# A change to a kernel

A Trainium2 kernel in raw Bass. Each change is traced through the code before it is run; then its result is given, and at the end why.

## The inputs

From the reference program:

~~~python
kernel_name = 'mk_recurrent_d1_jaxref_r8_f4af7a'
~~~

The reference program's inputs, by name, type and shape:

~~~text
L0_attn_x: float32 [4, 256, 512]
L0_attn_wq: float32 [512, 4096]
L0_attn_wk: float32 [512, 1024]
L0_attn_wv: float32 [512, 1024]
L0_attn_wo: float32 [4096, 512]
L0_ffn_w1: int32 [5504, 64]
L0_ffn_s1: float32 [11008]
L0_ffn_w2: int32 [5504, 64]
L0_ffn_s2: float32 [11008]
L0_ffn_w3: int32 [5504, 64]
L0_ffn_s3: float32 [11008]
~~~

## The kernel

This version passes the check below.

~~~python
from contextlib import ExitStack
import numpy as np
import concourse.bass as bass
from concourse import mybir
B, SEQ, D = 4, 256, 512
HD, NQ, NKV = 128, 32, 8
GH = NQ // NKV
HALF = HD // 2
F = 1376
GROUP = 64
P = 128
TOK = B * SEQ
NT = TOK // P
DT = D // P
IT = 512
FT = -(-F // P)
FR = F - (FT - 1) * P
PK = D // 2
R2 = F * D // 2 // GROUP // P
EPS = 1e-5
SM = float(HD) ** -0.5
NEG = -3.0e38
RING = 5
CHUNKS = 6 + GH
ALL_W = CHUNKS * NKV
C_COS, C_SIN, C_MASK, C_ID, C_W = 0, SEQ, 2 * SEQ, 2 * SEQ + 3 * P, 2 * SEQ + 4 * P
def build(nc, x, wq, wk, wv, wo, w1, s1, w2, s2, w3, s3, const, out):
    f32, f32r, i32 = mybir.dt.float32, mybir.dt.float32r, mybir.dt.int32
    ALU, ACT = mybir.AluOpType, mybir.ActivationFunctionType
    x_v = x.rearrange("b (t p) d -> p (b t) d", p=P)
    out_v = out.rearrange("b (t p) d -> p (b t) d", p=P)
    wq_v = wq.rearrange("(t p) n -> p t n", p=P)
    wk_v = wk.rearrange("(t p) n -> p t n", p=P)
    wv_v = wv.rearrange("(t p) n -> p t n", p=P)
    w13_v = [w.rearrange("(h r) c -> h (r c)", r=PK // GROUP) for w in (w1, w3)]
    s13_v = [s.rearrange("(h g) -> h g", g=D // GROUP) for s in (s1, s3)]
    w2_v = w2.rearrange("(p r) c -> p (r c)", r=R2)
    s2_v = s2.rearrange("(p g) -> p g", g=2 * R2)
    ctx = ExitStack()
    with ctx:
        def sb(name, shape, dt, at=ctx):
            return at.enter_context(nc.sbuf_tensor(name, shape, dt))
        def sem(name):
            return ctx.enter_context(nc.semaphore(name))
        gate = sb("gate", [P, NT, D], f32)
        cst = sb("cst", [P, C_W], f32)
        cos, sin = cst[:, C_COS:C_COS + SEQ], cst[:, C_SIN:C_SIN + SEQ]
        mask, ident = cst[:, C_MASK:C_MASK + 3 * P], cst[:, C_ID:C_ID + P]
        raw = sb("raw", [P, RING, D], f32)
        xh = sb("xh", [P, DT, TOK], f32r)
        xl = sb("xl", [P, DT, TOK], f32r)
        main = ctx.enter_context(ExitStack())
        ffn = ctx.enter_context(ExitStack())
        packed = sb("packed", [P, 4, 2, PK], i32, ffn)
        s13 = sb("s13", [P, FT, 2, D // GROUP], f32, ffn)
        nib = sb("nib", [P, 2, 2 * PK], i32, ffn)
        W13 = sb("W13", [P, 2, 2, D], f32, ffn)
        W13h = sb("W13h", [P, 2, 2, DT, P], f32r, ffn)
        W13l = sb("W13l", [P, 2, 2, DT, P], f32r, ffn)
        act_h = sb("act_h", [P, 2, IT], f32, ffn)
        NR2 = 11
        packed2 = sb("packed2", [P, 2, NR2 * GROUP], i32, ffn)
        nib2 = sb("nib2", [P, 2, NR2 * GROUP], i32, ffn)
        s2s = sb("s2s", [P, 2 * R2], f32, ffn)
        W2h = sb("W2h", [P, FT, D], f32r, ffn)
        W2l = sb("W2l", [P, FT, D], f32r, ffn)
        stat = sb("stat", [P, NT, 6], f32, ffn)
        mv = sb("mv", [P, NT, 2], f32, ffn)
        std = sb("std", [P, 4, NT], f32, ffn)
        early = ffn.enter_context(ExitStack())
        xn = sb("xn", [P, NT, D], f32, early)
        W2n = sb("W2n", [P, R2, 2, GROUP], f32, early)
        early.close()
        hid_hl = sb("hid_hl", [P, 2, 2, 2, TOK], f32r, ffn)
        hh = [hid_hl[:, s // 2, 0, s % 2, :] for s in range(4)]
        hl = [hid_hl[:, s // 2, 1, s % 2, :] for s in range(4)]
        ffn.close()
        wih = sb("wih", [P, 6, DT, P], f32r, main)
        wil = sb("wil", [P, 6, DT, P], f32r, main)
        woh = sb("woh", [P, GH, D], f32r, main)
        wol = sb("wol", [P, GH, D], f32r, main)
        q = sb("q", [P, 2, GH, IT], f32, main)
        k = sb("k", [P, 2, IT], f32, main)
        vT = sb("vT", [P, IT], f32, main)
        vh = sb("vh", [P, 2, IT // P, HD], f32r, main)
        vl = sb("vl", [P, 2, IT // P, HD], f32r, main)
        swap = sb("swap", [P, 2, IT], f32, main)
        probs = sb("probs", [P, 2 * GH, 3 * P], f32, main)
        mx = sb("mx", [P, 2 * GH, 2], f32, main)
        pace = sb("pace", [P, 2], f32, main)
        nmx = sb("nmx", [P, 2 * GH, 2], f32, main)
        rsum = sb("rsum", [P, 2 * GH, 2], f32, main)
        rinv = sb("rinv", [P, 2 * GH, 2], f32, main)
        ph = sb("ph", [P, 3, GH * P], f32r, main)
        pl = sb("pl", [P, 3, GH * P], f32r, main)
        oh = sb("oh", [P, 4, GH, P], f32r, main)
        ol = sb("ol", [P, 4, GH, P], f32r, main)
        acc = sb("acc", [P, NT, D], f32, main)
        bank = [ctx.enter_context(nc.psum_tensor(f"bank{i}", [P, 512], f32)) for i in range(8)]
        S_B, PJ_B, T_B, O_B = bank[0:2], bank[2:4], bank[4:6], bank[6:8]
        const_in, s13_in, s2_in, out_done = sem("const_in"), sem("s13_in"), sem("s2_in"), sem("out_done")
        x_in = [sem(f"x_in{i}") for i in range(4)]
        w13_in = [sem(f"w13_in{i}") for i in range(4)]
        w2_in = [sem(f"w2_in{i}") for i in range(2)]
        raw_in = [sem(f"raw_in{i}") for i in range(RING)]
        zeroed, stats_done, mv_done, ln_small, std_done = (
            sem("zeroed"), sem("stats_done"), sem("mv_done"), sem("ln_small"), sem("std_done"))
        xn_done, xT_ps, xh_done, xl_done = sem("xn_done"), sem("xT_ps"), sem("xh_done"), sem("xl_done")
        nib_done, W13_done, W13_ps, W13h_done, W13l_done = (
            sem("nib_done"), sem("W13_done"), sem("W13_ps"), sem("W13h_done"), sem("W13l_done"))
        nib2_done, W2_done, W2_ps, W2h_done = sem("nib2_done"), sem("W2_done"), sem("W2_ps"), sem("W2h_done")
        ab_ps, silu_done, h_done, hh_done, hl_done = (
            sem("ab_ps"), sem("silu_done"), sem("h_done"), sem("hh_done"), sem("hl_done"))
        ffn_ps, ffn_read, gate_done = sem("ffn_ps"), sem("ffn_read"), sem("gate_done")
        scores_ps, masked, nmax_done, exp_done, rinv_done, probs_done = (
            sem("scores_ps"), sem("masked"), sem("nmax_done"), sem("exp_done"), sem("rinv_done"),
            sem("probs_done"))
        proj_ps, cos_done, swapped, sin_done, rope_done = (
            sem("proj_ps"), sem("cos_done"), sem("swapped"), sem("sin_done"), sem("rope_done"))
        vT_done, v_ps, vh_done, vl_done = sem("vT_done"), sem("v_ps"), sem("vh_done"), sem("vl_done")
        pT_ps, ph_done, pl_done = sem("pT_ps"), sem("ph_done"), sem("pl_done")
        o_ps, oh_done, ol_done = sem("o_ps"), sem("oh_done"), sem("ol_done")
        y_ps, acc_done = sem("y_ps"), sem("acc_done")
        wh_done, wl_done = sem("wh_done"), sem("wl_done")
        gated, final = sem("gated"), sem("final")
        def wait(eng, s, value):
            if isinstance(value, int) and value <= 0:
                return
            eng.wait_ge(s, value)
        def cnt(per, g, bp, c):
            return 2 * per * g + (per * bp + c)
        def spread(ap, *sizes):
            return ap.to_broadcast(list(sizes))
        block = ctx.enter_context(nc.Block())
        def wo_chunk(g, h):
            return CHUNKS * g + (6 + h)
        def in_chunk(g, c):
            return CHUNKS * g + c
        @block.sync
        def _(sp):
            for i in range(4):
                sp.dma_start(xn[:, 2 * i:2 * i + 2, :], x_v[:, 2 * i:2 * i + 2, :]).then_inc(x_in[i], 16)
                if i == 0:
                    sp.dma_start(cst[:, :], const).then_inc(const_in, 16)
            def load13(t):
                rows = P if t < FT - 1 else FR
                wait(sp, nib_done, t - 3)
                for m in range(2):
                    sp.dma_start(packed[0:rows, t % 4, m, :], w13_v[m][t * P:t * P + rows, :]) \
                        .then_inc(w13_in[t % 4], 16)
            sp.wait_ge(zeroed, 3)
            for m in range(2):
                sp.dma_start(s13[:, 0:FT - 1, m, :],
                             s13_v[m][0:(FT - 1) * P, :].rearrange("(t p) g -> p t g", p=P)).then_inc(s13_in, 16)
                sp.dma_start(s13[0:FR, FT - 1, m, :], s13_v[m][(FT - 1) * P:F, :]).then_inc(s13_in, 16)
            load13(0)
            load13(1)
            sp.dma_start(s2s[:, :], s2_v).then_inc(s2_in, 16)
            for i in range(4):
                r0, r1 = NR2 * i, min(NR2 * i + NR2, R2)
                wait(sp, nib2_done, i - 1)
                sp.dma_start(packed2[:, i % 2, 0:(r1 - r0) * GROUP],
                             w2_v[:, r0 * GROUP:r1 * GROUP]).then_inc(w2_in[i % 2], 16)
                if i < 2:
                    load13(2 + i)
            for t in range(4, FT):
                load13(t)
            def load_in(w, g, c):
                src = (wk_v, wv_v)[c][:, :, bass.ds(g * HD, HD)] if c < 2 else \
                    wq_v[:, :, bass.ds(g * (GH * HD) + (c - 2) * HD, HD)]
                s = w if isinstance(w, int) else c + CHUNKS
                sp.dma_start(raw[:, s % RING, :].rearrange("p (t n) -> p t n", t=DT), src) \
                    .then_inc(raw_in[s % RING], 16)
            for c in range(6):
                wait(sp, wl_done, c - RING + 1)
                load_in(c, 0, c)
            def group_loads(g, last):
                for h in range(GH):
                    wait(sp, wl_done, wo_chunk(g, h) - RING + 1)
                    sp.dma_start(raw[:, (6 + h) % RING, :], wo[bass.ds(g * (GH * HD) + h * HD, HD), :]) \
                        .then_inc(raw_in[(6 + h) % RING], 16)
                if not last:
                    for c in range(6):
                        wait(sp, wl_done, in_chunk(g + 1, c) - RING + 1)
                        load_in(None, g + 1, c)
            group_loads(0, False)
            with sp.Fori(1, NKV - 1) as g:
                group_loads(g, False)
            group_loads(NKV - 1, True)
            for t in range(NT + RING):
                if t < NT:
                    if t < RING:
                        sp.wait_ge(wl_done, ALL_W + t - RING + 1)
                    else:
                        sp.wait_ge(final, t - RING + 1)
                    sp.dma_start(raw[:, (ALL_W + t) % RING, :], x_v[:, t, :]).then_inc(raw_in[(ALL_W + t) % RING], 16)
                if t >= RING:
                    sp.wait_ge(final, t - RING + 1)
                    sp.dma_start(out_v[:, t - RING, :], gate[:, t - RING, :]).then_inc(out_done, 16)
            sp.wait_ge(out_done, 16 * NT)
        @block.gpsimd
        def _(pool):
            def hid_lo(t, s4):
                for half in range(2):
                    pool.wait_ge(hh_done, 2 * t + (half + 1))
                    cols = slice(half * IT, half * IT + IT)
                    nc.gpsimd.tensor_tensor(hl[s4][:, cols], act_h[:, half, :], hh[s4][:, cols].bitcast(f32),
                                            ALU.subtract).then_inc(hl_done, 1)
            for t in range(2):
                hid_lo(t, t)
            with pool.Fori(0, 2) as v:
                for j in range(4):
                    hid_lo(4 * v + (2 + j), (2 + j) % 4)
            hid_lo(FT - 1, (FT - 1) % 4)
            def w_lo(w, slot, hi, lo):
                pool.wait_ge(wh_done, w + 1)
                nc.gpsimd.tensor_tensor(lo, raw[:, slot, :], hi.bitcast(f32), ALU.subtract).then_inc(wl_done, 1)
            def flat(ap):
                return ap.rearrange("p t n -> p (t n)")
            def lo_in(g, c):
                w_lo(in_chunk(g, c), c % RING, flat(wih[:, c]), flat(wil[:, c]))
            def lo_wo(g, h):
                w_lo(wo_chunk(g, h), (6 + h) % RING, woh[:, h, :], wol[:, h, :])
            def sin_part(g, bp, c):
                s = (5 * bp + c) % 2
                pool.wait_ge(swapped, cnt(5, g, bp, c + 1))
                v = swap[:, s, :].rearrange("p (b n) -> p b n", b=2)
                nc.gpsimd.tensor_tensor(v, v, spread(sin.unsqueeze(1), P, 2, SEQ), ALU.mult).then_inc(sin_done, 1)
            pool.wait_ge(gate_done, 1)
            for c in range(6):
                lo_in(0, c)
            for c in range(5):
                sin_part(0, 0, c)
            def step(g, bp, last):
                ng, nbp = (g, 1) if bp == 0 else (g + 1, 0)
                more = not (last and bp == 1)
                w = bp == 0
                nxt = w and not last
                if more:
                    sin_part(ng, nbp, 0)
                if w:
                    lo_wo(g, 0)
                    lo_wo(g, 1)
                if more:
                    sin_part(ng, nbp, 1)
                if w:
                    lo_wo(g, 2)
                    lo_wo(g, 3)
                if nxt:
                    lo_in(g + 1, 0)
                    lo_in(g + 1, 1)
                if more:
                    sin_part(ng, nbp, 2)
                    sin_part(ng, nbp, 3)
                if nxt:
                    lo_in(g + 1, 2)
                    lo_in(g + 1, 3)
                if more:
                    sin_part(ng, nbp, 4)
                if nxt:
                    lo_in(g + 1, 4)
                    lo_in(g + 1, 5)
            def group(g, last=False):
                step(g, 0, last)
                step(g, 1, last)
            group(0)
            with pool.Fori(1, NKV - 1) as g:
                group(g)
            group(NKV - 1, True)
        @block.scalar
        def _(act):
            act.wait_ge(ln_small, 1)
            nc.scalar.activation(std[:, 1, :], std[:, 0, :], ACT.Sqrt).then_inc(std_done, 1)
            for i in range(NT):
                act.wait_ge(xT_ps, i + 1)
                nc.scalar.activation(xh[:, :, i * P:(i + 1) * P],
                                     bank[i % 4][:, :].rearrange("p (t n) -> p t n", t=DT),
                                     ACT.Copy).then_inc(xh_done, 1)
            def w13_hi(t, s2_):
                for m in range(2):
                    act.wait_ge(W13_ps, 2 * t + (m + 1))
                    wait(act, ab_ps, 4 * t - 4)
                    nc.scalar.activation(W13h[:, s2_, m].rearrange("p t n -> p (t n)"), bank[m][:, :],
                                         ACT.Copy).then_inc(W13h_done, 1)
            def hidden(t, u, s4):
                for half in range(2):
                    act.wait_ge(ab_ps, 4 * t + (2 * half + 1))
                    wait(act, hl_done, 2 * t + (half - 1))
                    nc.scalar.activation(act_h[:, half, :], bank[2 + 2 * half][:, :], ACT.Silu) \
                        .then_inc(silu_done, 1)
                for half in range(2):
                    act.wait_ge(h_done, 2 * t + (half + 1))
                    wait(act, ffn_ps, 8 * u - 8)
                    nc.scalar.activation(hh[s4][:, half * IT:half * IT + IT], act_h[:, half, :],
                                         ACT.Copy).then_inc(hh_done, 1)
            def w2_hi(t):
                act.wait_ge(W2_ps, t + 1)
                nc.scalar.activation(W2h[:, t, :].rearrange("h (p j) -> h j p", j=4)[0:(P if t < FT - 1 else FR)],
                                     bank[6 + t % 2][0:(P if t < FT - 1 else FR), :]
                                     .rearrange("h (j p) -> h j p", j=4), ACT.Copy).then_inc(W2h_done, 1)
            w13_hi(0, 0)
            w13_hi(1, 1)
            hidden(0, 0, 0)
            for t in range(6):
                w2_hi(t)
            w13_hi(2, 0)
            hidden(1, 0, 1)
            for t in range(6, FT):
                w2_hi(t)
            with act.Fori(0, 2) as v:
                for j in range(4):
                    w13_hi(4 * v + (3 + j), (3 + j) % 2)
                    hidden(4 * v + (2 + j), 2 * v + (1 + j // 2), (2 + j) % 4)
            hidden(FT - 1, FT // 2, (FT - 1) % 4)
            act.wait_ge(ffn_read, FT + 6 * NT)
            for i in range(2):
                nc.scalar.activation(gate[:, 4 * i:4 * i + 4, :], gate[:, 4 * i:4 * i + 4, :], ACT.Silu) \
                    .then_inc(gate_done, 1)
            def w_hi(slot, use, hi):
                act.wait_ge(raw_in[slot], 16 * use)
                nc.scalar.activation(hi, raw[:, slot, :], ACT.Copy).then_inc(wh_done, 1)
            def hi_in(g, c):
                wait(act, proj_ps, cnt(6, g, -1, c + 1))
                w_hi(c % RING, 2 * g + (c // RING + 1), wih[:, c].rearrange("p t n -> p (t n)"))
            def hi_wo(g, h):
                wait(act, y_ps, 8 * g)
                w_hi((6 + h) % RING, 2 * g + ((6 + h) // RING + 1), woh[:, h, :])
            def halves(g, bp, c):
                a = 5 * bp + c
                act.wait_ge(proj_ps, cnt(6, g, bp, (c + 2 if c else 1)))
                wait(act, rope_done, cnt(5, g, bp, c - 1))
                src = PJ_B[(c + 1 if c else 0) % 2]
                nc.scalar.activation(swap[0:HALF, a % 2, :], src[HALF:P, :], ACT.Copy)
                nc.scalar.activation(swap[HALF:P, a % 2, :], src[0:HALF, :], ACT.Copy).then_inc(swapped, 1)
            def v_out(g, bp):
                act.wait_ge(proj_ps, cnt(6, g, bp, 2))
                wait(act, v_ps, cnt(1, g, bp, 0))
                nc.scalar.activation(vT[:, :], PJ_B[1][:, :], ACT.Copy).then_inc(vT_done, 1)
            def v_hi(g, bp, t_bank):
                act.wait_ge(v_ps, cnt(1, g, bp, 1))
                wait(act, o_ps, cnt(4, g, bp, -4))
                nc.scalar.activation(vh[:, bp].rearrange("p t n -> p (t n)"), t_bank[:, :],
                                     ACT.Copy).then_inc(vh_done, 1)
            def exps(g, bp, b, h):
                s = 4 * b + h
                act.wait_ge(nmax_done, cnt(8, g, bp, s + 1))
                for i, (c0, c1) in enumerate(((0, P), (P, 3 * P))):
                    e = nc.scalar.activation(probs[:, s, c0:c1], probs[:, s, c0:c1], ACT.Exp,
                                             bias=nmx[:, s, i:i + 1], scale=SM, accum_out=rsum[:, s, i:i + 1])
                e.then_inc(exp_done, 1)
            def p_hi(g, bp, b, r):
                j = 4 * b + r
                act.wait_ge(pT_ps, cnt(6, g, bp, 3 * b + r + 1))
                wait(act, o_ps, cnt(4, g, bp, 2 * b))
                nc.scalar.activation(ph[:, r, :], T_B[(7 * bp + j) % 2][:, :], ACT.Copy).then_inc(ph_done, 1)
            def o_hi(g, bp, j):
                act.wait_ge(o_ps, cnt(4, g, bp, j + 1))
                wait(act, y_ps, cnt(4, g, bp, j - 3))
                nc.scalar.activation(oh[:, j].rearrange("p h n -> p (h n)"), O_B[j % 2][:, :],
                                     ACT.Copy).then_inc(oh_done, 1)
            for c in range(6):
                hi_in(0, c)
            halves(0, 0, 0)
            v_out(0, 0)
            halves(0, 0, 1)
            v_hi(0, 0, T_B[1])
            for c in range(2, 5):
                halves(0, 0, c)
            def step(g, bp, last):
                ng, nbp = (g, 1) if bp == 0 else (g + 1, 0)
                more = not (last and bp == 1)
                w = bp == 0
                nxt = w and not last
                for h in range(GH):
                    exps(g, bp, 0, h)
                if more:
                    halves(ng, nbp, 0)
                    v_out(ng, nbp)
                if w:
                    hi_wo(g, 0)
                    hi_wo(g, 1)
                for r in range(3):
                    p_hi(g, bp, 0, r)
                if more:
                    halves(ng, nbp, 1)
                if w:
                    hi_wo(g, 2)
                    hi_wo(g, 3)
                if more:
                    v_hi(ng, nbp, T_B[(7 * bp + 3) % 2])
                o_hi(g, bp, 0)
                o_hi(g, bp, 1)
                if nxt:
                    hi_in(g + 1, 0)
                    hi_in(g + 1, 1)
                for h in range(GH):
                    exps(g, bp, 1, h)
                if more:
                    halves(ng, nbp, 2)
                    halves(ng, nbp, 3)
                if nxt:
                    hi_in(g + 1, 2)
                    hi_in(g + 1, 3)
                for r in range(3):
                    p_hi(g, bp, 1, r)
                if more:
                    halves(ng, nbp, 4)
                o_hi(g, bp, 2)
                o_hi(g, bp, 3)
                if nxt:
                    hi_in(g + 1, 4)
                    hi_in(g + 1, 5)
            def group(g, last=False):
                step(g, 0, last)
                step(g, 1, last)
            group(0)
            with act.Fori(1, NKV - 1) as g:
                group(g)
            group(NKV - 1, True)
        @block.vector
        def _(dve):
            nc.vector.memset(gate[:, :, :], 0.0).then_inc(zeroed, 1)
            nc.vector.memset(s13[:, FT - 1, :, :], 0.0).then_inc(zeroed, 1)
            nc.vector.memset(packed[:, (FT - 1) % 4, :, :], 0).then_inc(zeroed, 1)
            nc.vector.memset(W2h[FR:P, FT - 1, :].bitcast(f32), 0.0).then_inc(zeroed, 1)
            nc.vector.memset(W2l[FR:P, FT - 1, :].bitcast(f32), 0.0).then_inc(zeroed, 1)
            for i in range(NT):
                dve.wait_ge(x_in[i // 2], 16)
                nc.vector.bn_stats(stat[:, i, :], xn[:, i, :]).then_inc(stats_done, 1)
            for i in range(NT):
                dve.wait_ge(stats_done, i + 1)
                nc.vector.bn_aggr(mv[:, i, :], stat[:, i, :]).then_inc(mv_done, 1)
            dve.wait_ge(mv_done, NT)
            nc.vector.tensor_scalar(std[:, 0, :], mv[:, :, 1], EPS, None, ALU.add).then_inc(ln_small, 1)
            dve.wait_ge(std_done, 1)
            nc.vector.reciprocal(std[:, 2, :], std[:, 1, :]).then_inc(ln_small, 1)
            dve.wait_ge(ln_small, 2)
            nc.vector.tensor_tensor(std[:, 3, :], std[:, 2, :], std[:, 2, :], ALU.mult).then_inc(ln_small, 1)
            dve.wait_ge(ln_small, 3)
            nc.vector.tensor_tensor(std[:, 1, :], std[:, 3, :], std[:, 0, :], ALU.mult).then_inc(ln_small, 1)
            dve.wait_ge(ln_small, 4)
            nc.vector.tensor_scalar(std[:, 3, :], std[:, 1, :], -0.5, 1.5, ALU.mult, ALU.add).then_inc(ln_small, 1)
            dve.wait_ge(ln_small, 5)
            nc.vector.tensor_tensor(std[:, 1, :], std[:, 3, :], std[:, 2, :], ALU.mult).then_inc(ln_small, 1)
            dve.wait_ge(ln_small, 6)
            for i in range(NT):
                nc.vector.tensor_scalar(xn[:, i, :], xn[:, i, :], mv[:, i, 0:1], std[:, 1, i:i + 1],
                                        ALU.subtract, ALU.mult).then_inc(xn_done, 1)
            def x_lo(i):
                dve.wait_ge(xh_done, i + 1)
                cols = slice(i * P, (i + 1) * P)
                nc.vector.tensor_tensor(xl[:, :, cols], bank[i % 4][:, :].rearrange("p (t n) -> p t n", t=DT),
                                        xh[:, :, cols].bitcast(f32), ALU.subtract).then_inc(xl_done, 1)
            def dequant13(t, s4, use):
                dve.wait_ge(w13_in[s4], 32 * use)
                wait(dve, W13_done, t)
                src = packed[:, s4].rearrange("p m c -> p (m c)")
                nc.vector.tensor_scalar(nib[:, 0, :], src, 4, None, ALU.arith_shift_right)
                nc.vector.tensor_scalar(nib[:, 1, :], src, 15, 8, ALU.bitwise_and, ALU.bitwise_xor) \
                    .then_inc(nib_done, 1)
                dve.wait_ge(nib_done, t + 1)
                wait(dve, W13_ps, 2 * t - 2)
                n = [nib[:, i, :].rearrange("p (g c) -> p g c", c=GROUP) for i in range(2)]
                sc = s13[:, bass.ds(t, 1), :, :].rearrange("p o m (g n) -> p n (o m g)", n=2)
                o = W13[:, s4 % 2].rearrange("p m (g n c) -> p n (m g) c", n=2, c=GROUP)
                GS = 2 * DT
                nc.vector.tensor_tensor(o[:, 0], n[0], spread(sc[:, 0].unsqueeze(2), P, GS, GROUP), ALU.mult)
                nc.vector.scalar_tensor_tensor(out=o[:, 1], in0=n[1], scalar=-8.0,
                                               in1=spread(sc[:, 1].unsqueeze(2), P, GS, GROUP),
                                               op0=ALU.add, op1=ALU.mult).then_inc(W13_done, 1)
            def w13_lo(t, s2_):
                for m in range(2):
                    dve.wait_ge(W13h_done, 2 * t + (m + 1))
                    nc.vector.tensor_tensor(W13l[:, s2_, m].rearrange("p t n -> p (t n)"), bank[m][:, :],
                                            W13h[:, s2_, m].rearrange("p t n -> p (t n)").bitcast(f32),
                                            ALU.subtract).then_inc(W13l_done, 1)
            def hid(t):
                for half in range(2):
                    dve.wait_ge(silu_done, 2 * t + (half + 1))
                    dve.wait_ge(ab_ps, 4 * t + (2 * half + 2))
                    nc.vector.tensor_tensor(act_h[:, half, :], act_h[:, half, :], bank[3 + 2 * half][:, :],
                                            ALU.mult).then_inc(h_done, 1)
            def dequant2(i):
                r0, r1 = NR2 * i, min(NR2 * i + NR2, R2)
                n = r1 - r0
                dve.wait_ge(w2_in[i % 2], 16 * (i // 2 + 1))
                wait(dve, W2_done, i)
                src = packed2[:, i % 2, 0:n * GROUP]
                nc.vector.tensor_scalar(nib2[:, 0, 0:n * GROUP], src, 4, None, ALU.arith_shift_right)
                nc.vector.tensor_scalar(nib2[:, 1, 0:n * GROUP], src, 15, 8, ALU.bitwise_and,
                                        ALU.bitwise_xor).then_inc(nib2_done, 1)
                dve.wait_ge(nib2_done, i + 1)
                nb = [nib2[:, a, 0:n * GROUP].rearrange("p (r c) -> p r c", c=GROUP) for a in range(2)]
                sc = s2s[:, 2 * r0:2 * r1].rearrange("p (r n) -> p n r", n=2)
                nc.vector.tensor_tensor(W2n[:, r0:r1, 0, :], nb[0], spread(sc[:, 0].unsqueeze(2), P, n, GROUP),
                                        ALU.mult)
                nc.vector.scalar_tensor_tensor(out=W2n[:, r0:r1, 1, :], in0=nb[1], scalar=-8.0,
                                               in1=spread(sc[:, 1].unsqueeze(2), P, n, GROUP),
                                               op0=ALU.add, op1=ALU.mult).then_inc(W2_done, 1)
            def w2_lo(t):
                rows = P if t < FT - 1 else FR
                dve.wait_ge(W2h_done, t + 1)
                perm = "h (p j) -> h j p"
                nc.vector.tensor_tensor(W2l[:, t, :].rearrange(perm, j=4)[0:rows],
                                        bank[6 + t % 2][0:rows, :].rearrange("h (j p) -> h j p", j=4),
                                        W2h[:, t, :].bitcast(f32).rearrange(perm, j=4)[0:rows],
                                        ALU.subtract).then_inc(ffn_read, 1)
            def ffn_add(u):
                for i in range(NT):
                    dve.wait_ge(ffn_ps, 8 * u + (i + 1))
                    wait(dve, ffn_read, 8 * u + (FT + i - 7))
                    nc.vector.tensor_tensor(gate[:, i, :], gate[:, i, :], bank[6 + (FT + i) % 2][:, :],
                                            ALU.add).then_inc(ffn_read, 1)
            dve.wait_ge(s13_in, 64)
            dve.wait_ge(zeroed, 5)
            dequant13(0, 0, 1)
            for i in range(4):
                x_lo(i)
            dequant13(1, 1, 1)
            for i in range(4, NT):
                x_lo(i)
            w13_lo(0, 0)
            w13_lo(1, 1)
            dve.wait_ge(s2_in, 16)
            for i in range(4):
                dequant2(i)
            hid(0)
            dequant13(2, 2, 1)
            for t in range(6):
                w2_lo(t)
            w13_lo(2, 0)
            hid(1)
            dequant13(3, 3, 1)
            for t in range(6, FT):
                w2_lo(t)
            for t in range(2, FT - 1):
                w13_lo(t + 1, (t + 1) % 2)
                if t + 2 < FT:
                    dequant13(t + 2, (t + 2) % 4, (t + 2) // 4 + 1)
                hid(t)
                if t % 2:
                    ffn_add(t // 2 - 1)
            hid(FT - 1)
            ffn_add(FT // 2 - 1)
            ffn_add(FT // 2)
            dve.wait_ge(gate_done, 1)
            nc.vector.memset(acc[:, :, :], 0.0).then_inc(zeroed, 1)
            def cos_part(g, bp, c):
                dve.wait_ge(swapped, cnt(5, g, bp, c + 1))
                wait(dve, scores_ps, cnt(8, g, bp, -8))
                dst = q[:, bp, c - 1, :] if c else k[:, bp, :]
                nc.vector.tensor_tensor(dst.rearrange("p (b n) -> p b n", b=2),
                                        PJ_B[(c + 1 if c else 0) % 2][:, :].rearrange("p (b n) -> p b n", b=2),
                                        spread(cos.unsqueeze(1), P, 2, SEQ), ALU.mult).then_inc(cos_done, 1)
            def rotate(g, bp, c):
                dve.wait_ge(sin_done, cnt(5, g, bp, c + 1))
                dve.wait_ge(cos_done, cnt(5, g, bp, c + 1))
                dst = q[:, bp, c - 1, :] if c else k[:, bp, :]
                nc.vector.tensor_tensor(dst, dst, swap[:, (5 * bp + c) % 2, :], ALU.add).then_inc(rope_done, 1)
            def negate(g, bp, b, h):
                s = 4 * b + h
                dve.wait_ge(masked, cnt(8, g, bp, s + 1))
                nc.vector.tensor_scalar(nmx[:, s, :], mx[:, s, :], -SM, None, ALU.mult).then_inc(nmax_done, 1)
            def masking(g, bp, b):
                wait(dve, pT_ps, cnt(6, g, bp, 3 * b - 3))
                for h in range(GH):
                    s = 4 * b + h
                    dve.wait_ge(scores_ps, cnt(8, g, bp, s + 1))
                    if h:
                        negate(g, bp, b, h - 1)
                    else:
                        nc.vector.memset(pace[:, b:b + 1], 0.0)
                    for i, (c0, c1) in enumerate(((0, P), (P, 3 * P))):
                        m = nc.vector.tensor_tensor_reduce(
                            out=probs[:, s, c0:c1], in0=S_B[s % 2][:, c0:c1], in1=mask[:, c0:c1], scale=1.0,
                            scalar=NEG, op0=ALU.add, op1=ALU.max, accum_out=mx[:, s, i:i + 1])
                    m.then_inc(masked, 1)
                negate(g, bp, b, GH - 1)
            def normalise(g, bp, b, h):
                s = 4 * b + h
                dve.wait_ge(exp_done, cnt(8, g, bp, s + 1))
                nc.vector.reciprocal(rinv[:, s, :], rsum[:, s, :]).then_inc(rinv_done, 1)
                dve.wait_ge(rinv_done, cnt(8, g, bp, s + 1))
                for i, (c0, c1) in enumerate(((0, P), (P, 3 * P))):
                    m = nc.vector.tensor_scalar(probs[:, s, c0:c1], probs[:, s, c0:c1], rinv[:, s, i:i + 1], None,
                                                ALU.mult)
                m.then_inc(probs_done, 1)
            def p_lo(g, bp, b, r):
                dve.wait_ge(ph_done, cnt(6, g, bp, 3 * b + r + 1))
                nc.vector.tensor_tensor(pl[:, r, :], T_B[(7 * bp + 4 * b + r) % 2][:, :], ph[:, r, :].bitcast(f32),
                                        ALU.subtract).then_inc(pl_done, 1)
            def v_lo(g, bp, t_bank):
                dve.wait_ge(vh_done, cnt(1, g, bp, 1))
                nc.vector.tensor_tensor(vl[:, bp].rearrange("p t n -> p (t n)"), t_bank[:, :],
                                        vh[:, bp].rearrange("p t n -> p (t n)").bitcast(f32),
                                        ALU.subtract).then_inc(vl_done, 1)
            def o_lo(g, bp, j):
                dve.wait_ge(oh_done, cnt(4, g, bp, j + 1))
                nc.vector.tensor_tensor(ol[:, j].rearrange("p h n -> p (h n)"), O_B[j % 2][:, :],
                                        oh[:, j].rearrange("p h n -> p (h n)").bitcast(f32),
                                        ALU.subtract).then_inc(ol_done, 1)
            def accumulate(g, bp, t):
                dve.wait_ge(y_ps, cnt(4, g, bp, t + 1))
                wait(dve, acc_done, cnt(4, g, bp, t - 7))
                a = acc[:, 4 * bp + t, :]
                nc.vector.tensor_tensor(a, a, O_B[t % 2][:, :], ALU.add).then_inc(acc_done, 1)
            cos_part(0, 0, 0)
            cos_part(0, 0, 1)
            rotate(0, 0, 0)
            v_lo(0, 0, T_B[1])
            cos_part(0, 0, 2)
            rotate(0, 0, 1)
            cos_part(0, 0, 3)
            rotate(0, 0, 2)
            cos_part(0, 0, 4)
            rotate(0, 0, 3)
            rotate(0, 0, 4)
            dve.wait_ge(zeroed, 6)
            dve.wait_ge(const_in, 16)
            def step(g, bp, last):
                ng, nbp = (g, 1) if bp == 0 else (g + 1, 0)
                more = not (last and bp == 1)
                masking(g, bp, 0)
                if more:
                    cos_part(ng, nbp, 0)
                normalise(g, bp, 0, 0)
                normalise(g, bp, 0, 1)
                if more:
                    rotate(ng, nbp, 0)
                normalise(g, bp, 0, 2)
                normalise(g, bp, 0, 3)
                for r in range(3):
                    p_lo(g, bp, 0, r)
                if more:
                    cos_part(ng, nbp, 1)
                    v_lo(ng, nbp, T_B[(7 * bp + 3) % 2])
                o_lo(g, bp, 0)
                o_lo(g, bp, 1)
                if more:
                    rotate(ng, nbp, 1)
                masking(g, bp, 1)
                if more:
                    cos_part(ng, nbp, 2)
                    cos_part(ng, nbp, 3)
                    rotate(ng, nbp, 2)
                for h in range(GH):
                    normalise(g, bp, 1, h)
                if more:
                    rotate(ng, nbp, 3)
                for r in range(3):
                    p_lo(g, bp, 1, r)
                if more:
                    cos_part(ng, nbp, 4)
                o_lo(g, bp, 2)
                o_lo(g, bp, 3)
                if more:
                    rotate(ng, nbp, 4)
                for t in range(4):
                    accumulate(g, bp, t)
            def group(g, last=False):
                step(g, 0, last)
                step(g, 1, last)
            group(0)
            with dve.Fori(1, NKV - 1) as g:
                group(g)
            group(NKV - 1, True)
            for t in range(NT):
                dve.wait_ge(acc_done, 8 * (NKV - 1) + t + 1)
                dve.wait_ge(gate_done, 2)
                nc.vector.tensor_tensor(acc[:, t, :], acc[:, t, :], gate[:, t, :], ALU.mult).then_inc(gated, 1)
                dve.wait_ge(gated, t + 1)
                w = ALL_W + t
                dve.wait_ge(raw_in[w % RING], 16 * (w // RING + 1))
                nc.vector.tensor_tensor(gate[:, t, :], acc[:, t, :], raw[:, w % RING, :], ALU.add).then_inc(final, 1)
        @block.tensor
        def _(pe):
            def three(out_, pairs):
                n = len(pairs)
                for i, (sh, sl, mh, ml) in enumerate(pairs):
                    nc.tensor.matmul(out_, sh, mh, start=(i == 0), stop=False)
                    nc.tensor.matmul(out_, sh, ml, start=False, stop=False)
                    m = nc.tensor.matmul(out_, sl, mh, start=False, stop=(i == n - 1))
                return m
            pe.wait_ge(const_in, 16)
            for i in range(NT):
                pe.wait_ge(xn_done, i + 1)
                wait(pe, xl_done, i - 3)
                for d in range(DT):
                    m = nc.tensor.transpose(bank[i % 4][:, d * P:(d + 1) * P], xn[:, i, d * P:(d + 1) * P], ident)
                m.then_inc(xT_ps, 1)
            def w13_turn(t, s2_):
                pe.wait_ge(W13_done, t + 1)
                for m in range(2):
                    wait(pe, W13l_done, 2 * t + (m - 1))
                    for d in range(DT):
                        i = nc.tensor.transpose(bank[m][:, d * P:(d + 1) * P],
                                                W13[:, s2_, m, d * P:(d + 1) * P], ident)
                    i.then_inc(W13_ps, 1)
            def w13_mult(t, s2_):
                for half in range(2):
                    wait(pe, h_done, 2 * t + (half - 1))
                    cols = slice(half * IT, half * IT + IT)
                    for m in range(2):
                        pe.wait_ge(W13l_done, 2 * t + (m + 1))
                        three(bank[2 + 2 * half + m][:, :],
                              [(W13h[:, s2_, m, d, :], W13l[:, s2_, m, d, :], xh[:, d, cols], xl[:, d, cols])
                               for d in range(DT)]).then_inc(ab_ps, 1)
            def w2_turn(t):
                rows = P if t < FT - 1 else FR
                wait(pe, ffn_read, t - 1)
                W2f = W2n[:, :, :, :].rearrange("p r n c -> p (r n c)")
                for j in range(4):
                    i = nc.tensor.transpose(bank[6 + t % 2][0:rows, j * P:(j + 1) * P],
                                            W2f[:, j * F + t * P:j * F + t * P + rows], ident)
                i.then_inc(W2_ps, 1)
            def w2_mult(u, pair):
                for i in range(NT):
                    if i == 0:
                        pe.wait_ge(hl_done, 4 * u + 2 * len(pair))
                    wait(pe, ffn_read, 8 * u + (FT + i - 1))
                    cols = slice(i * P, (i + 1) * P)
                    three(bank[6 + (FT + i) % 2][:, :],
                          [(hh[s][:, cols], hl[s][:, cols],
                            W2h[:, bass.ds(2 * u + e, 1), :].rearrange("p o d -> p (o d)"),
                            W2l[:, bass.ds(2 * u + e, 1), :].rearrange("p o d -> p (o d)"))
                           for e, s in enumerate(pair)]).then_inc(ffn_ps, 1)
            w13_wait = True
            pe.wait_ge(xl_done, NT)
            w13_turn(0, 0)
            w13_turn(1, 1)
            w13_mult(0, 0)
            pe.wait_ge(W2_done, 4)
            for t in range(6):
                w2_turn(t)
            w13_turn(2, 0)
            w13_mult(1, 1)
            for t in range(6, FT):
                w2_turn(t)
            with pe.Fori(0, 2) as v:
                for j in range(4):
                    w13_turn(4 * v + (3 + j), (3 + j) % 2)
                    w13_mult(4 * v + (2 + j), (2 + j) % 2)
                    if j % 2:
                        w2_mult(2 * v + j // 2, (0, 1) if j == 1 else (2, 3))
            w13_mult(FT - 1, (FT - 1) % 2)
            w2_mult(FT // 2 - 1, (0, 1))
            w2_mult(FT // 2, (2,))
            def project(g, bp, c):
                if bp == 0:
                    pe.wait_ge(wl_done, in_chunk(g, c) + 1)
                if c == 3:
                    wait(pe, vT_done, cnt(1, g, bp, 1))
                else:
                    r = {0: -1, 1: 0, 2: 1, 4: 2, 5: 3}[c]
                    wait(pe, cos_done, cnt(5, g, bp, r))
                cols = slice(bp * IT, bp * IT + IT)
                three(PJ_B[c % 2][:, :],
                      [(wih[:, c, d, :], wil[:, c, d, :], xh[:, d, cols], xl[:, d, cols])
                       for d in range(DT)]).then_inc(proj_ps, 1)
            def v_turn(g, bp, t_bank):
                pe.wait_ge(vT_done, cnt(1, g, bp, 1))
                for t in range(IT // P):
                    i = nc.tensor.transpose(t_bank[:, t * P:(t + 1) * P], vT[:, t * P:(t + 1) * P], ident)
                i.then_inc(v_ps, 1)
            def scores(g, bp, b, h):
                s = 4 * b + h
                if b == 0:
                    pe.wait_ge(rope_done, cnt(5, g, bp, h + 2))
                wait(pe, masked, cnt(8, g, bp, s - 1))
                c = b * SEQ
                nc.tensor.matmul(S_B[s % 2][:, 0:P], q[:, bp, h, c:c + P], k[:, bp, c:c + P], start=True, stop=True)
                nc.tensor.matmul(S_B[s % 2][:, P:3 * P], q[:, bp, h, c + P:c + SEQ], k[:, bp, c:c + SEQ],
                                 start=True, stop=True).then_inc(scores_ps, 1)
            def p_turn(g, bp, b, r, last):
                j = 4 * b + r
                if r == 0:
                    pe.wait_ge(probs_done, cnt(8, g, bp, 4 * b + 4))
                if j == 5:
                    if last:
                        pe.wait_ge(pl_done, cnt(6, g, bp, 2))
                    else:
                        pe.wait_ge(vl_done, cnt(1, g, bp, 2))
                else:
                    wait(pe, pl_done, cnt(6, g, bp, {0: -1, 1: 0, 2: 1, 4: 3, 6: 4}[j]))
                    if j == 1:
                        pe.wait_ge(vl_done, cnt(1, g, bp, 1))
                for h in range(GH):
                    i = nc.tensor.transpose(T_B[(7 * bp + j) % 2][:, h * P:(h + 1) * P],
                                            probs[:, 4 * b + h, r * P:(r + 1) * P], ident)
                i.then_inc(pT_ps, 1)
            def attend(g, bp, b):
                pe.wait_ge(vl_done, cnt(1, g, bp, 1))
                for t in range(2):
                    j = 2 * b + t
                    if b == 0:
                        wait(pe, acc_done, cnt(4, g, bp, t - 1))
                    else:
                        pe.wait_ge(ol_done, cnt(4, g, bp, t + 1))
                    blocks = ((0, 0),) if t == 0 else ((1, 0), (2, 1))
                    pe.wait_ge(pl_done, cnt(6, g, bp, 3 * b + (1 if t == 0 else 3)))
                    three(O_B[j % 2][:, :], [(vh[:, bp, 2 * b + kt, :], vl[:, bp, 2 * b + kt, :],
                                              ph[:, r, :], pl[:, r, :]) for r, kt in blocks]).then_inc(o_ps, 1)
            def out_project(g, bp, t):
                pe.wait_ge(ol_done, cnt(4, g, bp, t + 1 if t > 1 else t + 3))
                if t > 1:
                    pe.wait_ge(acc_done, cnt(4, g, bp, t - 1))
                if bp == 0 and t == 0:
                    pe.wait_ge(wl_done, wo_chunk(g, GH - 1) + 1)
                three(O_B[t % 2][:, :], [(oh[:, t, h, :], ol[:, t, h, :], woh[:, h, :], wol[:, h, :])
                                         for h in range(GH)]).then_inc(y_ps, 1)
            pe.wait_ge(gate_done, 1)
            pe.wait_ge(ffn_read, FT + 6 * NT)
            project(0, 0, 0)
            project(0, 0, 1)
            project(0, 0, 2)
            v_turn(0, 0, T_B[1])
            for c in range(3, 6):
                project(0, 0, c)
            def step(g, bp, last):
                ng, nbp = (g, 1) if bp == 0 else (g + 1, 0)
                more = not (last and bp == 1)
                for h in range(GH):
                    scores(g, bp, 0, h)
                if more:
                    project(ng, nbp, 0)
                    project(ng, nbp, 1)
                for r in range(3):
                    p_turn(g, bp, 0, r, not more)
                if more:
                    project(ng, nbp, 2)
                    pe.wait_ge(pl_done, cnt(6, g, bp, 2))
                    v_turn(ng, nbp, T_B[(7 * bp + 3) % 2])
                attend(g, bp, 0)
                for h in range(GH):
                    scores(g, bp, 1, h)
                if more:
                    project(ng, nbp, 3)
                    project(ng, nbp, 4)
                for r in range(3):
                    p_turn(g, bp, 1, r, not more)
                if more:
                    project(ng, nbp, 5)
                attend(g, bp, 1)
                for t in range(4):
                    out_project(g, bp, t)
            def group(g, last=False):
                step(g, 0, last)
                step(g, 1, last)
            group(0)
            with pe.Fori(1, NKV - 1) as g:
                group(g)
            group(NKV - 1, True)
def constants():
    inv = (np.float32(10000.0) ** (-np.arange(HALF, dtype=np.float32) / np.float32(HALF))).astype(np.float32)
    ang = np.arange(SEQ, dtype=np.float32)[None, :] * inv[:, None]
    cos, sin = np.cos(ang), np.sin(ang)
    c = np.zeros((P, C_W), np.float32)
    c[:, C_COS:C_COS + SEQ] = np.concatenate([cos, cos])
    c[:, C_SIN:C_SIN + SEQ] = np.concatenate([-sin, sin])
    i, j = np.arange(P)[:, None], np.arange(P)[None, :]
    for n, ok in enumerate((j <= i, j > i, j <= i)):
        c[:, C_MASK + n * P:C_MASK + (n + 1) * P] = np.where(ok, 0.0, NEG)
    c[:, C_ID:C_ID + P] = np.eye(P)
    return c
_INS = ["L0_attn_x", "L0_attn_wq", "L0_attn_wk", "L0_attn_wv", "L0_attn_wo",
        "L0_ffn_w1", "L0_ffn_s1", "L0_ffn_w2", "L0_ffn_s2", "L0_ffn_w3", "L0_ffn_s3"]
def kernel(**inputs):
    import numpy as _np
    import concourse.bacc as _bacc
    from concourse import mybir as _mybir
    from concourse.bass_utils import run_bass_kernel_spmd as _run
    nc = _bacc.Bacc("TRN2", target_bir_lowering=False, num_devices=1)
    arrays, args = {}, []
    for name, a in [(n, inputs[n]) for n in _INS] + [("constants", constants())]:
        a = _np.ascontiguousarray(a)
        arrays[f"in_{name}"] = a
        args.append(nc.dram_tensor(f"in_{name}", a.shape, _mybir.dt.from_np(a.dtype), kind="ExternalInput").ap())
    args.append(nc.dram_tensor("out_0", (B, SEQ, D), _mybir.dt.float32, kind="ExternalOutput").ap())
    build(nc, *args)
    r = _run(nc, [arrays], core_ids=[0])
    return r.results[0]["out_0"]
~~~

## The check

Each version is built for the chip and then run in the instruction-level simulator with its race detector on. The run must end, and the outputs must be finite and agree with the reference within bounds. A version can fail by a data race, a semaphore race, a deadlock, NaN or inf, wrong values, a read of memory that it has not written, or a refusal by the build. The simulator fills memory that was never written with NaN and refuses most reads of bytes that still belong to an earlier tile.

## Change 1, to the kernel above

~~~diff
--- before.py
+++ after.py
@@ -290,7 +290,8 @@
                         .then_inc(silu_done, 1)
                 for half in range(2):
                     act.wait_ge(h_done, 2 * t + (half + 1))
-                    wait(act, ffn_ps, 8 * u - 8)
+                    if not isinstance(u, int) or u:
+                        act.wait_ge(ffn_read, 8 * u + (FT - 8))
                     nc.scalar.activation(hh[s4][:, half * IT:half * IT + IT], act_h[:, half, :],
                                          ACT.Copy).then_inc(hh_done, 1)
             def w2_hi(t):
@@ -724,7 +725,6 @@
                             W2h[:, bass.ds(2 * u + e, 1), :].rearrange("p o d -> p (o d)"),
                             W2l[:, bass.ds(2 * u + e, 1), :].rearrange("p o d -> p (o d)"))
                            for e, s in enumerate(pair)]).then_inc(ffn_ps, 1)
-            w13_wait = True
             pe.wait_ge(xl_done, NT)
             w13_turn(0, 0)
             w13_turn(1, 1)
~~~

### Trace

1. Hunks in diff order.
 - Hunk 1, ACT `hidden(t, u, s4)`, second loop: the wait on `ffn_ps` at `8 * u - 8` before the copy into `hh[s4]` becomes a wait on `ffn_read` at `8 * u + (FT - 8)`, skipped only for an integer `u` equal to 0. It touches `hid_hl`, `ffn_ps` and `ffn_read`.
 - Hunk 2, PE: the assignment `w13_wait = True` goes.

2. Hunk 2: no printed line reads `w13_wait`; the calls are to `wait`, a different name. No instruction changes.

3. Constants: F = 1376 gives FT = 11 and FR = 96, so the new value is 8u + 3. The callers pass u = 0 for t = 0 and 1, `2 * v + (1 + j // 2)` for t = 2..9, and `FT // 2` = 5 for t = 10. Hence u = t // 2 throughout. For u = 0 the old value was -8, which `wait` drops; the new guard also drops it. A loop expression is not an int, so `or` short-circuits and the wait is emitted. For u = 1 the old loop value was 0; the new one is 11. `wait_ge` already takes expressions of this kind elsewhere.

4. Does the new value still protect the old contents of `hh[s4]`? Tile t reuses the slot of tile t-4, which PE reads in `w2_mult(u - 2)`. Its eight groups bring `ffn_ps` to 8(u-1), the old value. `ffn_read` is incremented by `w2_lo` (11 times) and then by `ffn_add` (8 per pair), so 8u + 3 = 11 + 8(u-1) means that `ffn_add(u - 2)` has finished. Its last addition waits `ffn_ps` at 8(u-2) + 8 = 8(u-1). The new wait therefore implies the old one through DVE.

5. Can other increments of `ffn_read` meet the wait early? All are DVE instructions: `w2_lo(0..5)`, `w2_lo(6..10)`, then `ffn_add(0)` onwards. The Trainium skill gives VectorE a strict FIFO queue, and each increment sits on the engine instruction itself. There is one producer, and the count is never cleared. The 19th increment can only be the last addition of pair 0. PE and ACT already wait on the same stream.

6. Could the later signal deadlock?
 - t = 2, u = 1, value 11: DVE runs `w2_lo(6..10)` before its loop at t = 2, and ACT has issued every `w2_hi` before `hidden(2)`. PE issues `w2_turn(6..10)` before its Fori. Nothing there needs hh[2].
 - t = 4, u = 2, value 19: DVE at t = 3 runs `hid(3)` and then `ffn_add(0)`. That needs `w2_mult(0)`, issued by PE at v = 0, j = 1, which waits `hl_done` 4, from tiles 0 and 1 only.
 - The preceding ACT wait is `h_done` at 9, raised by `hid(4)`, which DVE issues after `ffn_add(0)`. The order already required DVE to reach past that addition.
 - t = 6, value 27: `ffn_add(1)` runs at DVE t = 5, before `hid(6)`; `w2_mult(1)` waits `hl_done` 8, from tiles 0 to 3.
 - t = 8, value 35: `ffn_add(2)` runs at DVE t = 7, before `hid(8)`.
 - t = 10, value 43: `ffn_add(3)` runs at t = 9, before `hid(10)`; `w2_mult(3)` waits `hl_done` 16, tiles 0 to 7.
 Odd tiles use the same value as the even tile before. No cycle forms.

7. What else leaned on the removed `ffn_ps` wait? Pool writes `hl[s4]` after `hh_done`, which follows the copy, so PE's reads of the old `hl` remain covered by the chain of step 4. The later reuse of ffn space by `wih` and the rest follows ACT's `act.wait_ge(ffn_read, FT + 6 * NT)`, unchanged.

8. Aliasing: `hid_hl` starts where `xn` did. `xn` takes 16384 bytes, `W2n` the next 43 × 2 × 64 × 4 = 22016. hh[2] and hh[3] start at 16384 and 20480, so they lie on `W2n`. Does tile 2 overwrite weights still being transposed? ACT's `w2_hi(10)` waited `W2_ps` 11 before `hidden(2)`, and value 11 on `ffn_read` covers the same reads again. Tiles 0 and 1 lie on `xn`; their u = 0 path is untouched, and the transposes of `xn` were ordered before by ACT's `xT_ps` waits up to 8.

9. Weighing: the riskiest access is the copy into `hh[s4]` from t = 4 on, which the new wait orders through DVE. It is closed by `dve.wait_ge(ffn_ps, 8 * u + (i + 1))` ahead of the addition that increments `ffn_read`. Values and arithmetic are unchanged. The forecast is a pass.

Verdict before the run: it passes the check (chance of passing: 96 in 100).

### Result

The version passed the check.

## Why change 1 passed

A near version deadlocked:

~~~text
DeadlockException: Deadlock detected!
simulate(): machine quiescent with 50 timeline(s) still parked — deadlock:
  core 0 I-1609: parked on SemWait { wait: SyncWait { sync_type: semaphore, id: 136, ant_name: Some("W2h_done"), wait_mode: sem_ge_imm, wait_value: Some(1), wait_reg: None }, receive_overhead_ns: 7 }
  core 0 I-264: parked on SemWait { wait: SyncWait { sync_type: semaphore, id: 140, ant_name: Some("hh_done"), wait_mode: sem_ge_imm, wait_value: Some(1), wait_reg: None }, receive_overhead_ns: 35 }
[cut]
~~~

From that version to this one:

~~~diff
--- before.py
+++ after.py
@@ -291,5 +291,6 @@
                 for half in range(2):
                     act.wait_ge(h_done, 2 * t + (half + 1))
-                    act.wait_ge(ffn_read, 8 * u + (FT - 8))
+                    if not isinstance(u, int) or u:
+                        act.wait_ge(ffn_read, 8 * u + (FT - 8))
                     nc.scalar.activation(hh[s4][:, half * IT:half * IT + IT], act_h[:, half, :],
                                          ACT.Copy).then_inc(hh_done, 1)
~~~

The change could most easily have broken at the first tile. With u = 0 the new value is 8·0 + (11 − 8) = 3, and `ffn_read` first rises in DVE's `w2_lo(0)`, which waits `W2h_done` at 1. That increment comes from `w2_hi(0)`, which ACT issues only after `hidden(0, 0, 0)`. A wait for 3 inside `hidden(0, 0, 0)` would therefore wait on work queued behind it on ACT.

The line `if not isinstance(u, int) or u:` emits no wait there, as the old value −8 was dropped by `wait`. From u = 1 on, 8u + 3 equals 11 + 8(u − 1): all eleven `w2_lo`, then the additions through `ffn_add(u - 2)`. DVE reaches these without needing the copy being held.

The near version lacks that guard. Its message shows I-1609 parked on `W2h_done` at 1, which fits DVE in `w2_lo(0)`, and I-264 parked on `hh_done` at 1, which fits Pool in `hid_lo(0, 0)`. ACT's own wait is likely in the cut part.

The deciding rule comes from the code: an in-order engine must not wait for an increment that depends on its own later instruction.

On a chip. No chip run of this version is shown, and a pass in the simulator leaves that open.

The trace in hindsight. The forecast was right. Step 3 decided it: at u = 0 "the new guard also drops it", while loop expressions keep the wait. Step 6 confirmed values 11, 19, 27, 35 and 43 for u = 1 to 5, and step 4 that each implies the old `ffn_ps` bound 8(u − 1). The trace left one thing unsaid: step 6 begins at t = 2, so it never states that an unguarded wait for 3 at t = 0 would be circular through `w2_hi(0)`; the near version's run supplies that. The pass settles for the simulator that no wait cycle or reported race arises from the exchange.

To carry over. When a wait is moved to a semaphore raised later in a chain, evaluate it at the first trips and check that the engine that waits does not itself issue, further down its queue, an instruction which that increment needs.
